# A change to a kernel

A Trainium2 kernel in raw Bass. Each change is traced through the code before it is run; then its result is given, and at the end why.

## The inputs

From the reference program:

~~~python
kernel_name = 'mk_seq_preln_d2_jaxref_r8_2b0eb3'
~~~

The reference program's inputs, by name, type and shape:

~~~text
L0_attn_x: float32 [4, 1024, 128]
L0_attn_ln1_g: float32 [128]
L0_attn_ln1_b: float32 [128]
L0_attn_Wq: float32 [128, 1024]
L0_attn_bq: float32 [1024]
L0_attn_Wk: float32 [128, 1024]
L0_attn_bk: float32 [1024]
L0_attn_Wv: float32 [128, 1024]
L0_attn_bv: float32 [1024]
L0_attn_Wg: float32 [128, 1024]
L0_attn_bg: float32 [1024]
L0_attn_decay_logit: float32 [16]
L0_attn_Wo: float32 [1024, 128]
L0_attn_bo: float32 [128]
L0_attn_ln2_g: float32 [128]
L0_attn_ln2_b: float32 [128]
L0_attn_W1: float32 [128, 512]
L0_attn_b1: float32 [512]
L0_attn_W2: float32 [512, 128]
L0_attn_b2: float32 [128]
L0_ffn_Wg: float32 [128, 16]
L0_ffn_bg: float32 [16]
L0_ffn_bias: float32 [16]
L0_ffn_W1: float32 [16, 128, 256]
L0_ffn_b1: float32 [16, 256]
L0_ffn_W2: float32 [16, 256, 128]
L0_ffn_b2: float32 [16, 128]
L1_attn_Wq: float32 [128, 128]
L1_attn_bq: float32 [128]
L1_attn_Wk: float32 [128, 128]
L1_attn_bk: float32 [128]
L1_attn_Wv: float32 [128, 128]
L1_attn_bv: float32 [128]
L1_attn_Wo: float32 [128, 128]
L1_attn_bo: float32 [128]
L1_ffn_Wq: float32 [128, 128]
L1_ffn_bq: float32 [128]
L1_ffn_Wk: float32 [128, 128]
L1_ffn_bk: float32 [128]
L1_ffn_Wv: float32 [128, 128]
L1_ffn_bv: float32 [128]
L1_ffn_Wo: float32 [128, 128]
L1_ffn_bo: float32 [128]
L1_ffn_Wg: float32 [128, 8]
L1_ffn_bg: float32 [8]
L1_ffn_W1: float32 [8, 128, 512]
L1_ffn_b1: float32 [8, 512]
L1_ffn_W2: float32 [8, 512, 128]
L1_ffn_b2: float32 [8, 128]
L1_ffn_g1: float32 [128]
L1_ffn_be1: float32 [128]
L1_ffn_g2: float32 [128]
L1_ffn_be2: float32 [128]
~~~

## The kernel

This version passes the check below. Parts that the changes do not touch are left out, as marked.

~~~python
import numpy as np
import concourse.bass as bass
from concourse import mybir
from contextlib import ExitStack, contextmanager
F32 = mybir.dt.float32
F32R = mybir.dt.float32r
U32 = mybir.dt.uint32
ALU = mybir.AluOpType
ACT = mybir.ActivationFunctionType
AX = mybir.AxisListType
B, L, D = 4, 1024, 128
P = 128
NT = L // P
HALF = 512
NH = L // HALF
TPH = HALF // P
CH = 16 * 64 // P
FF = 512 // P
HEADS, DH = 16, 8
# ... lines 20 to 39 stand in the diff
CONSTS, at = {}, 0
for name, n in (("iota", P), ("iota128", B * NT), ("keep", 16 * B * NT), ("before", P), ("ones", P),
# ... lines 42 to 46 left out
def stage(nc, *names):
    with ExitStack() as ctx:
        sems = [ctx.enter_context(nc.semaphore(n)) for n in names]
# ... lines 50 to 52 left out
        first = 0
        for n in range(1, len(numbers) + 1):
            if n == len(numbers) or numbers[n] != numbers[n - 1] + 1:
                nc.gpsimd.sem_clear(range(numbers[first], numbers[n - 1] + 1))
                first = n
        nc.all_engine_barrier()
def chain(eng, sem):
    done = [0]
    def link(ins):
        done[0] += 1
        ins.then_inc(sem, 1)
        eng.wait_ge(sem, done[0])
    return link
NORM = ("step", "var_ready", "std_ready", "tile_ready", "turned", "y_copied")
def norm_vector(dve, t, sems, src, dst, twice=None, row_gain=None, row_shift=None):
    step, var_ready, std_ready, tile_ready = sems[:4]
    link = chain(dve, step)
    ways = 1 if twice is None else 2
    var, std, rstd, tmp = (t[k][:, 0:ways, :] for k in ("var", "std", "rstd", "tmp"))
    for i in range(NT):
        last = dve.bn_stats(t["stats"][:, i, :], src[:, i, :])
    link(last)
    for i in range(NT):
        last = dve.bn_aggr(t["mv"][:, i, :], t["stats"][:, i, :])
    link(last)
    last = dve.tensor_scalar(t["var"][:, 0, :], t["mv"][:, :, 1], EPS, None, ALU.add)
    if twice is not None:
        last = dve.tensor_scalar(t["var"][:, 1, :], t["mv"][:, :, 1], 1 + EPS, EPS * EPS, ALU.mult, ALU.add)
# ... lines 81 to 87 left out
    for way, to in ((1, twice), (0, dst)):
        if to is None:
            continue
        for i in range(NT):
            last = dve.tensor_scalar(to[:, i, :], src[:, i, :], t["mv"][:, i, 0:1], t["rstd"][:, way, i:i + 1],
# ... lines 93 to 102 left out
def norm_scalar_copy(act, t, sems, dst_t, gain=None, shift=None, bank0=0):
    turned, y_copied = sems[4:6]
    for h in range(NH):
        act.wait_ge(turned, TPH * (h + 1))
        out, bank = dst_t[:, h * HALF:(h + 1) * HALF], t["psum"][:, bank0 + h, :]
# ... lines 108 to 115 left out
                     t["ident"][:, :]).then_inc(sems[4], 1)
# ... lines 117 to 127 left out
    with stage(nc, *NORM, "high", "w_high") as (block, *sems, high, w_high):
        @block.sync
        def _(sp):
            sp.wait_ge(t["first_loaded"], 16 * (FIRST_LOADS - 4))
        @block.vector
        def _(dve):
            norm_vector(dve, t, sems, t["x"](), t["xn"], twice=t["yn"])
            for i in range(4):
                dve.wait_ge(w_high, i + 1)
                dve.tensor_tensor(w.low[:, i, :], t["ffh"][:, i, :], w.high[:, i, :].bitcast(F32),
                                  ALU.subtract)
            take_low_inputs(dve, t, high)
        @block.scalar
        def _(act):
            norm_scalar_root(act, t, sems, 2)
            act.wait_ge(t["weights_loaded"], 16 * 4)
            for i in range(4):
                act.activation(w.high[:, i, :], t["ffh"][:, i, :], ACT.Copy).then_inc(w_high, 1)
            norm_scalar_copy(act, t, sems, t["y_f"], t["col"]("ln1_g"), t["col"]("ln1_b"))
            split_inputs(act, t, sems, high)
        @block.tensor
        def _(pe):
            norm_tensor(pe, t, sems, t["yn"])
def recurrence(nc, t, w):
    units = [(c, h) for c in range(CH) for h in range(NH)]
    NB, LAG, BANKS = 3, 2, 6
    psum, col = t["psum"], t["col"]
# ... lines 155 to 197 left out
            norm_scalar_copy(act, t, sems, t["y_t"], col("ln2_g"), col("ln2_b"))
# ... lines 199 to 236 left out
    psum, col = t["psum"], t["col"]
# ... lines 238 to 266 left out
        def _(pool):
            link = chain(pool, x_step)
            link(pool.tensor_tensor(t["x"](), t["x"](), t["x2"][:, :, :], ALU.add))
            link(pool.tensor_tensor(t["x"](), t["x"](), t["row"]("b2"), ALU.add))
# ... lines 271 to 281 left out
    lg, mx, ix, sel, wt, tmp = (t[k] for k in ("lg", "mx8", "ix8", "sel", "wt", "tmp2"))
# ... lines 283 to 291 left out
        last = dve.max(mx[:, i, :], lg[:, i, :])
    link(last)
    for i in range(B * NT):
        last = dve.max_index(ix[:, i, :], mx[:, i, :], lg[:, i, :])
# ... lines 296 to 308 left out
    psum, T, TE = t["psum"], B * NT, B * NT * E
# ... lines 310 to 316 left out
        def _(act):
            act.wait_ge(to_exp, 1)
            if layer:
                act.activation(lg[:, :, :], lg[:, :, :], ACT.Exp).then_inc(exped, 1)
            else:
                act.activation(t["tmp2"][:, :, 1], t["tmp2"][:, :, 0], ACT.Exp).then_inc(exped, 1)
        @block.tensor
        def _(pe):
            pe.wait_ge(both_ready, 1)
            both_flat = both[:, :, :].rearrange("p t e -> p (t e)")
            pe.matmul(psum[:, 0, 0:TE], t["before"][:, :], both_flat, start=True, stop=True)
            pe.matmul(psum[:, 1, 0:TE], t["ones"][:, :], both_flat, start=True, stop=True).then_inc(counted, 1)
# ... lines 329 to 365 left out
    psum, T = t["psum"], B * NT
    sel, hi, lo, G = t["sel"], t["hi"], t["lo"], INV
# ... lines 368 to 398 left out
        def _(pe):
            for n in range(pairs):
                if n % G == 0:
                    pe.wait_ge(lo_ready, n // G + 1)
                pe.wait_ge(hi_ready, n + 1)
                last = pe.matmul(psum[:, 2, 0:tiles], t["lo_hot"][:, (n // G) % 2, n % G, :],
                                 t["hi_hot"][:, n % (2 * G), 0:tiles], start=(n == 0), stop=(n == pairs - 1))
                last.then_inc(used, 1)
def expert_tiles(nc, t, it, KT, F, func):
    psum, W1, W2, B1 = t["psum"], 0, F * P, 2 * F * P
    B2 = B1 + F
    NX, NST = PLACES, 3
    with stage(nc, "indices", "staged", "turned", "x_ready", "hidden", "activated", "y_done", "y_ready") as \
# ... lines 412 to 472 left out
        def _(act):
            for i in range(KT):
                act.wait_ge(hidden, i + 1)
                if i >= 2:
                    act.wait_ge(y_done, i - 1)
                for f in range(F):
                    act.activation(t["hid"][:, i % 2, f, :], psum[:, 2 + i % 2, f * P:(f + 1) * P], func,
                                   bias=t["stage"][:, i % NST, B1 + f:B1 + f + 1]).then_inc(activated, 1)
# ... lines 481 to 497 left out
                dve.tensor_copy(t["stage"][:, i % NST, :], t["ew"][:, bass.ds(e, 1), :]
                                .rearrange("p a c -> p (a c)")).then_inc(staged, 1)
# ... lines 500 to 521 left out
def gate_logits(nc, t, w, layer, b, E, src, row_gain=None, row_shift=None):
    with stage(nc, *NORM, "done", "logit_step", "stored") as (block, *sems, done, logit_step, stored):
        @block.sync
        def _(sp):
            sp.wait_ge(sems[3], NT)
            sp.dma_start(t["n_rows"][bass.ds(b * L, L), :].rearrange("(i p) d -> p i d", p=P),
                         t["xn"][:, :, :]).then_inc(stored, 16)
            sp.wait_ge(stored, 16)
        if layer == 1:
            @block.gpsimd
            def _(pool):
                pool.wait_ge(sems[3], NT)
                pool.tensor_copy(t["n_view"](), t["xn"][:, :, :])
        @block.scalar
        def _(act):
            norm_scalar_root(act, t, sems)
            norm_scalar_copy(act, t, sems, t["y_t"])
        @block.tensor
        def _(pe):
            norm_tensor(pe, t, sems, t["xn"])
            for i in range(NT):
                pe.wait_ge(sems[5], i // TPH + 1)
                last = pe.matmul(t["psum"][:, 2, i * E:(i + 1) * E], t["y_t"][:, i * P:(i + 1) * P],
                                 w.gate[layer][:, 0:E], start=True, stop=True)
            last.then_inc(done, 1)
        @block.vector
        def _(dve):
# ... lines 549 to 551 left out
            dve.tensor_tensor(v, t["psum"][:, 2, 0:NT * E].rearrange("p (t e) -> p t e", e=E),
                              t["grow"](f"moe{layer}_bg", E), ALU.add).then_inc(logit_step, 1)
# ... lines 554 to 556 left out
def finish(nc, t, b):
    xn, x2, x = t["xn"], t["x2"], t["x"]
    with stage(nc, *NORM, "copied", "mixed", "fetched", "added") as (block, *sems, copied, mixed, fetched, added):
# ... lines 560 to 569 left out
        def _(act):
            norm_scalar_root(act, t, sems)
        @block.vector
        def _(dve):
            combine(dve, t, b, copied, mixed, lambda i, n: xn[:, i:i + n, :], t["n_view"])
            norm_vector(dve, t, sems, xn, x2, row_gain=t["row"]("g2"), row_shift=t["row"]("be2"))
            dve.wait_ge(sems[3], NT)
            for h in range(NH):
                dve.tensor_tensor(x(h * TPH, TPH), x(h * TPH, TPH), x2[:, h * TPH:(h + 1) * TPH, :],
                                  ALU.add).then_inc(added, 1)
def attention_inputs(nc, t, w, layer, a, b):
    psum, col = t["psum"], t["col"]
    wq, wk, wqr, wkr, wv, wo = w.att[layer]
    jobs = [(k, h) for k in range(2) for h in range(NH)]
# ... lines 584 to 600 stand in the diff
        def _(pe):
            norm_tensor(pe, t, sems, t["xn"], 6)
# ... lines 603 to 609 left out
            for i in range(NT):
                last = pe.matmul(psum[:, 4 + i // TPH, (i % TPH) * P:(i % TPH + 1) * P], t["y_t"][:, i * P:(i + 1) * P],
                                 wv, start=True, stop=True)
                if i % TPH == TPH - 1:
                    last.then_inc(v_done, 1)
        @block.vector
        def _(dve):
# ... lines 617 to 619 left out
            for n, (k, h) in enumerate(jobs):
# ... lines 621 to 623 left out
                if n >= 2:
                    dve.wait_ge(summed, n - 1)
                    dve.wait_ge(low, n - 1)
                dve.scalar_tensor_tensor(a["ra"][:, n % 2, :], psum[:, 2 * (n % 2), :], col(f"att{layer}_b{name}"),
                                         t["cos"][:, s], ALU.add, ALU.mult).then_inc(rot_a, 1)
                dve.wait_ge(proj_done, 2 * n + 2)
                dve.scalar_tensor_tensor(a["rb"][:, n % 2, :], psum[:, 2 * (n % 2) + 1, :],
                                         col(f"att{layer}_b{name}r"), t["sin"][:, s],
                                         ALU.add, ALU.mult).then_inc(rot_used, 1)
                dve.wait_ge(rot_a, n + 1)
                dve.wait_ge(rot_used, n + 1)
                dve.tensor_tensor(a["rot"][:, n % 2, :], a["ra"][:, n % 2, :], a["rb"][:, n % 2, :],
                                  ALU.add).then_inc(summed, 1)
# ... lines 637 to 644 stand in the diff
                k, h = jobs[n]
# ... lines 646 to 652 stand in the diff
            pool.tensor_tensor(t["sum"](), (t["x"]() if layer == 0 else t["xn"][:, :, :]),
                               t["row"](f"att{layer}_bo"), ALU.add)
# ... lines 655 to 657 left out
        def _(act):
            norm_scalar_root(act, t, sems)
            norm_scalar_copy(act, t, sems, t["y_t"], bank0=6)
# ... lines 661 to 926 stand in the diff
        def sb(name, shape, dt=F32, where=ctx):
            names[name] = names.get(name, 0) + 1
            return where.enter_context(nc.sbuf_tensor(f"{name}_{names[name]}", shape, dt))
        t = {}
        t["psum"] = ctx.enter_context(nc.psum_tensor("psum", [P, 8, HALF], F32))
        for name in ("xn", "x2"):
            t[name] = sb(name, [P, NT, D])
        x_all, n_all = sb("x_all", [P, B * NT, D]), sb("n_all", [P, B * NT, D])
        t["y_t"] = sb("y_t", [P, L])
# ... lines 936 to 946 stand in the diff
            t[name] = sb(name, [P, 2, NT])
        t["col"] = lambda name, i=0: cols[:, COLS[name][0] + i:COLS[name][0] + i + 1]
# ... lines 949 to 951 left out
        att = sb("att", [P, 2, 6, P])
        w.att = [[att[:, i, k, :] for k in range(6)] for i in range(2)]
        gate_w = sb("gate_w", [P, 2, 16])
        w.gate = [gate_w[:, i, :] for i in range(2)]
        t["wt"], t["w_now"] = sb("wt", [P, B * NT, 2]), sb("w_now", [P, NT, 2])
# ... lines 957 to 963 stand in the diff
        def view(tiles, b):
            return lambda i=0, n=NT: tiles[:, bass.ds(b * NT + i, n), :]
        x_v = x_in.rearrange("b (i p) d -> p (b i) d", p=P)
        with stage(nc, "loaded") as (block, loaded):
            @block.sync
            def _(sp):
                for to, of in ((x_all[:, 0:NT, :], x_v[:, 0:NT, :]), (cols[:, :], cols_in), (t["ident"][:, :], ident_in)):
                    sp.dma_start(to, of).then_inc(loaded, 16)
                sp.wait_ge(loaded, 48)
            @block.scalar
            def _(act):
                act.wait_ge(loaded, 48)
                lo, hi = COLS["decay"]
                act.activation(t["decay"][:, :], cols[:, lo:hi], ACT.Sigmoid)
# ... lines 978 to 981 left out
        def load_experts(layer):
            nc.sync.dma_start(t["ew"][:, :, :], (moe0_in, moe1_in)[layer]).then_inc(t["moe_loaded"], 16)
        room_for_experts(16, 2)
        with ExitStack() as scope:
# ... lines 986 to 991 left out
            t["yn"], t["y_f"] = sb("yn", [P, NT, D], where=scope), sb("y_f", [P, L], where=scope)
            t["y_high"], t["y_low"] = (sb(n, [P, L], F32R, where=scope) for n in ("y_high", "y_low"))
# ... lines 994 to 1000 stand in the diff
            load_experts(0)
# ... lines 1002 to 1007 left out
        def mixture(layer, E, F, func, rounds, KT, prepare):
            W, tiles, T = 2 * F * P + F + D, rounds * KT, B * NT
            with ExitStack() as scope:
# ... lines 1011 to 1024 left out
                t["stage"] = sb("stage", [P, 3, W], where=scope)
                t["hi"], t["lo"] = sb("hi", [P, T, 2], where=scope), sb("lo", [P, T, 2], where=scope)
# ... lines 1027 to 1040 left out
                for eng in (nc.vector, nc.tensor, nc.gpsimd):
                    eng.wait_ge(t["moe_loaded"], 32 * (layer + 1))
# ... lines 1043 to 1054 left out
                def _(sp):
                    fetch(sp, t, 0, fetched)
                    sp.wait_ge(fetched, 16)
        mixture(0, 16, 2, ACT.Relu, 4, 20, lambda b: gate_logits(nc, t, w, 0, b, 16, t["x"]()))
        experts.close()
# ... lines 1060 to 1066 stand in the diff
                    for name in ("qh", "ql", "kh", "kl"):
# ... lines 1068 to 1070 left out
                    with stage(nc, "loaded") as (block, loaded):
                        @block.sync
                        def _(sp):
# ... lines 1074 to 1098 stand in the diff
                lambda b: gate_logits(nc, t, w, 1, b, 8, t["n_view"](), t["row"]("g1"), t["row"]("be1")))
        experts.close()
        with ExitStack() as scope:
# ... lines 1102 to 1105 left out
            nc.sync.wait_ge(t["out_stored"], 16 * NH * B)
def layout(i):
# ... lines 1108 to 1114 left out
    def put(name, a):
        c[:, COLS[name][0]:COLS[name][1]] = a
# ... lines 1117 to 1122 left out
    for k, name in enumerate(("L1_attn_", "L1_ffn_")):
# ... lines 1124 to 1130 stand in the diff
    row = np.stack([i[rows[n]] for n in ROWS])
    gates = np.zeros((len(GATES), 16), np.float32)
    gates[0], gates[1], gates[2, 0:8] = i["L0_ffn_bg"], i["L0_ffn_bias"], i["L1_ffn_bg"]
# ... lines 1134 to 1141 stand in the diff
        att.append(np.stack([wq, wk, swap(wq), swap(wk), wv, wo], 1))
    gate_w = np.zeros((P, 2, 16), np.float32)
# ... lines 1144 to 1152 left out
    def expert_weights(name):
        w1, w2, b1, b2 = (i[name + n] for n in ("W1", "W2", "b1", "b2"))
        e = w1.shape[0]
        return np.concatenate([
            w1.transpose(1, 0, 2), np.reshape(np.reshape(w2, (e, -1, P, D)).transpose(2, 0, 1, 3), (P, e, -1)),
            np.reshape(b1, (e, -1, P)).transpose(2, 0, 1), np.broadcast_to(b2[None], (P, e, D))], 2)
# ... lines 1159 to 1165 stand in the diff
        "att": np.stack(att, 1), "gate": gate_w, "consts": consts,
# ... lines 1167 to 1178 left out
~~~

## The check

Each version is built for the chip and then run in the instruction-level simulator with its race detector on. The run must end, and the outputs must be finite and agree with the reference within bounds. A version can fail by a data race, a semaphore race, a deadlock, NaN or inf, wrong values, a read of memory that it has not written, or a refusal by the build. The simulator fills memory that was never written with NaN and refuses most reads of bytes that still belong to an earlier tile.

## Change 1, to the kernel above

~~~diff
--- before.py
+++ after.py
@@ -20,20 +20,22 @@
 GH = 4
 NG = HEADS // GH
 GR = GH * DH
-VW = 32
+VW = DH + 1
+ROWS_QK = 3 * DH
+PART_STORES = 6
 EPS = 1e-5
 COLS, at = {}, 0
 for name, n in (("ln1_g", 1), ("ln1_b", 1), ("bq", CH), ("bk", CH), ("bv", CH), ("bg", CH), ("decay", CH),
                 ("ln2_g", 1), ("ln2_b", 1), ("b1", FF),
                 ("att0_bq", 1), ("att0_bk", 1), ("att0_bqr", 1), ("att0_bkr", 1),
-                ("att1_bq", 1), ("att1_bk", 1), ("att1_bqr", 1), ("att1_bkr", 1), ("head_mask", GH)):
+                ("att1_bq", 1), ("att1_bk", 1), ("att1_bqr", 1), ("att1_bkr", 1)):
     COLS[name] = (at, at + n)
     at += n
 NCOLS = at
 ROWS = {name: i for i, name in enumerate(("bo", "b2", "att0_bv", "att0_bo", "att1_bv", "att1_bo",
                                           "g1", "be1", "g2", "be2"))}
 GATES = {name: i for i, name in enumerate(("moe0_bg", "moe0_bias", "moe1_bg"))}
-FIRST_LOADS = 13
+FIRST_LOADS = 12
 INV = 8
 PLACES = 8
 SLOT_TILES = 80
@@ -584,17 +586,17 @@
     with stage(nc, *NORM, "proj_done", "rot_used", "summed", "high", "low", "v_done", "rot_a", "fetched",
                "copied", "mixed") as \
             (block, *sems, proj_done, rot_used, summed, high, low, v_done, rot_a, fetched, copied, mixed):
-        stored, before = t["parts_stored"], b * 64 + (1 + 64 * B * layer)
+        stored, before = t["parts_stored"], PART_STORES * 16 * (B * layer + b)
         @block.sync
         def _(sp):
             if layer == 0:
                 sp.wait_ge(mixed, 2 * NT)
                 fetch(sp, t, (b + 1) % B, fetched)
-            for k, (hi, lo) in enumerate((("qh", "ql"), ("kh", "kl"))):
-                sp.wait_ge(high, NH * (k + 1))
-                sp.dma_start(t["parts"][bass.ds(b, 1), 2 * k, :, :], a[hi][:, :].bitcast(F32)).then_inc(stored, 16)
-                sp.wait_ge(low, NH * (k + 1))
-                sp.dma_start(t["parts"][bass.ds(b, 1), 2 * k + 1, :, :], a[lo][:, :].bitcast(F32)).then_inc(stored, 16)
+            for k, (first, second, third) in enumerate((("qh", "qh", "ql"), ("kh", "kl", "kh"))):
+                for i, part in enumerate((first, second, third)):
+                    sp.wait_ge(low if part in ("ql", "kl") else high, NH * (k + 1))
+                    sp.dma_start(t["parts"][b, k, :, i * DH:(i + 1) * DH, :],
+                                 a[part][:, :].bitcast(F32)).then_inc(stored, 16)
             if layer == 0:
                 sp.wait_ge(fetched, 16)
         @block.tensor
@@ -637,8 +639,9 @@
             for h in range(NH):
                 dve.wait_ge(v_done, h + 1)
                 bias = t["rows"][:, ROWS[f"att{layer}_bv"]:ROWS[f"att{layer}_bv"] + 1, :].to_broadcast([P, TPH, D])
-                dve.tensor_tensor(t["v_all"][:, bass.ds(b * NT + h * TPH, TPH), :],
-                                  psum[:, 4 + h, :].rearrange("p (i d) -> p i d", d=D), bias, ALU.add)
+                dve.tensor_tensor(t["v_ext"][:, b * NT + h * TPH:b * NT + (h + 1) * TPH, :, 0:DH],
+                                  psum[:, 4 + h, :].rearrange("p (i h d) -> p i h d", i=TPH, d=DH),
+                                  bias.rearrange("p i (h d) -> p i h d", d=DH), ALU.add)
         @block.gpsimd
         def _(pool):
             def take_low(n):
@@ -646,7 +649,8 @@
                 s = slice(h * HALF, (h + 1) * HALF)
                 hi, lo = ((a["qh"], a["ql"]), (a["kh"], a["kl"]))[k]
                 pool.wait_ge(high, n + 1)
-                pool.wait_ge(stored, before)
+                if before:
+                    pool.wait_ge(stored, before)
                 pool.tensor_tensor(lo[:, s], a["rot"][:, n % 2, :], hi[:, s].bitcast(F32),
                                   ALU.subtract).then_inc(low, 1)
             pool.wait_ge(sems[3], NT)
@@ -661,266 +665,241 @@
             for n, (k, h) in enumerate(jobs):
                 s = slice(h * HALF, (h + 1) * HALF)
                 act.wait_ge(summed, n + 1)
-                act.wait_ge(stored, before)
+                if before:
+                    act.wait_ge(stored, before)
                 act.activation((a["qh"], a["kh"])[k][:, s], a["rot"][:, n % 2, :], ACT.Copy).then_inc(high, 1)
 UN = GH * NT
-NKF = 2
-NP = 8
+NKF = 4
+NP = 3 * GH
 S_BANK, NS = 0, 3
-M_BANK, NM = 3, 3
-O_BANK = 6
-MAX_UNITS = 30
-def load_group(sp, t, a, b, g, place, sem):
-    r = slice(g * GR, (g + 1) * GR)
-    for i, (q, k) in enumerate(((0, 2), (0, 3), (1, 2))):
-        rows = slice(i * GR, (i + 1) * GR)
-        sp.dma_start(a["qs"][rows, g, :].bitcast(F32), t["parts"][bass.ds(b, 1), q, r, :]).then_inc(sem, 16)
-        sp.dma_start(a["kf"][rows, place, :].bitcast(F32), t["parts"][bass.ds(b, 1), k, r, :]).then_inc(sem, 16)
-def mask_group(pool, t, a, g, place, masked):
-    for j in range(GH):
-        pool.tensor_scalar(a["kp"][:, g, j, :], a["kf"][:, place, :].bitcast(F32),
-                           t["col"]("head_mask", j), 1.0, ALU.mult, ALU.mult).then_inc(masked, 1)
-def score_for_maximum(pe, a, bank, g, u, h):
-    j, i = divmod(u, NT)
-    return pe.matmul(bank, a["qs"][:, g, i * P:(i + 1) * P], a["kp"][:, g, j, h * HALF:(h + 1) * HALF],
-                     start=True, stop=True)
-def subtract_maxima(dve, t, a, g, turned):
-    return dve.tensor_tensor(a["qs"][3 * GR:P, g, :].rearrange("p (i c) -> p i c", c=P),
-                             turned.unsqueeze(1).to_broadcast([UN, NT, P]), t["neg_diag"][3 * GR:P, :, :], ALU.mult)
-def attention_start(nc, t, layer, a):
+M_BANK, NM = 3, 2
+O_BANK = 7
+STEPS = NH * NT
+LEAD = 40
+GROUPS = B * NG
+def fill_plan():
+    plan = [[] for _ in range(GROUPS * STEPS + 8)]
+    first = [("max", *divmod(u, UN)) for u in range(LEAD)]
+    first.insert(UN, ("turn_max", 0, 0))
+    for u in range(LEAD, GROUPS * UN):
+        s = (u - LEAD) // 2
+        plan[s].append(("max", *divmod(u, UN)))
+    for g in range(GROUPS):
+        if g:
+            plan[STEPS * g - 3].append(("turn_max", g, 0))
+        for h in range(NH):
+            plan[STEPS * g + NT * (h + 1) + 1].append(("turn_out", g, h))
+        if g % NG == NG - 1:
+            s = STEPS * (g + 1)
+            plan[s + 3] += [("turn_o", g // NG, h) for h in range(NH)]
+            plan[s + 5] += [("project", g // NG, h) for h in range(NH)]
+    return first, plan
+def attention(nc, t, w, layer, a):
     psum = t["psum"]
-    with stage(nc, "loaded0", "loaded1", "loaded2", "cleared", "masked", "filled", "used", "merged", "turned") as \
-            (block, loaded0, loaded1, loaded2, cleared, masked, filled, used, merged, turned):
-        loaded = (loaded0, loaded1, loaded2)
+    first, plan = fill_plan()
+    fills = first + [f for at in plan for f in at]
+    number = {f: n for n, f in enumerate(fills)}
+    by_act = [f[0] == "turn_o" for f in fills]
+    nsteps = GROUPS * STEPS
+    heads = ((2, 0), (3, 1))
+    units = [j for _ in range(NT) for step in range(2) for j in heads[step]]
+    def place(u):
+        return u // GH, units[u]
+    with stage(nc, "loaded0", "loaded1", "loaded2", "loaded3", "row0", "row1", "cleared", "filled", "used", "turned",
+               "scored", "exped", "weighed", "out_copied", "recip", "o_copied") as \
+            (block, loaded0, loaded1, loaded2, loaded3, row0, row1, cleared, filled, used, turned,
+             scored, exped, weighed, out_copied, recip, o_copied):
+        loaded, row = (loaded0, loaded1, loaded2, loaded3), (row0, row1)
+        PIECES = 2 * GH
+        @block.gpsimd
+        def _(pool):
+            pool.memset(a["ks"][:, :, :].bitcast(F32), -1.0).then_inc(cleared, 1)
         @block.sync
         def _(sp):
-            sp.wait_ge(t["parts_stored"], 1 + 64 * B * (layer + 1))
+            def load(g):
+                if g >= NKF:
+                    sp.wait_ge(scored, GH * STEPS * (g - NKF + 1))
+                b, h0, n = g // NG, (g % NG) * GH, g % NKF
+                for k, to in enumerate((a["qs"], a["ks"])):
+                    for j in range(GH):
+                        sp.dma_start(to[GR * j:GR * j + ROWS_QK, n, :].bitcast(F32), t["parts"][b, k, h0 + j, :, :])\
+                            .then_inc(loaded[n], 16)
+            def store_maxima(g):
+                sp.wait_ge(turned, g + 1)
+                for j in range(GH):
+                    r = GR * j + ROWS_QK
+                    sp.dma_start(a["qs"][r:r + 1, g % NKF, :].bitcast(F32).rearrange("r (i c) -> r i c", c=P),
+                                 a["m_row"][NT * j:NT * (j + 1), g % 2, :].bitcast(F32)).then_inc(row[g % 2], 16)
+            sp.wait_ge(t["parts_stored"], PART_STORES * 16 * B * (layer + 1))
+            sp.wait_ge(cleared, 1)
             for g in range(3):
-                if g >= NKF:
-                    sp.wait_ge(masked, GH * (g - NKF + 1))
-                load_group(sp, t, a, 0, g, g % NKF, loaded[g])
-        @block.gpsimd
-        def _(pool):
-            pool.wait_ge(t["parts_stored"], 1 + 64 * B * (layer + 1))
-            link = chain(pool, cleared)
-            for n in range(NKF):
-                link(pool.memset(a["kf"][3 * GR:P, n, :].bitcast(F32), 1.0))
-            link(pool.memset(a["qs"][3 * GR:P, 0, :].bitcast(F32), 0.0))
-            for g in range(3):
-                pool.wait_ge(loaded[g], 96)
-                mask_group(pool, t, a, g, g % NKF, masked)
-        @block.tensor
-        def _(pe):
-            pe.wait_ge(loaded[0], 96)
-            pe.wait_ge(cleared, NKF + 1)
-            for n in range(UN * NH):
-                u, h = divmod(n, NH)
-                if u % NT == 0 and h == 0:
-                    pe.wait_ge(masked, u // NT + 1)
-                if n >= NM:
-                    pe.wait_ge(used, n - NM + 1)
-                score_for_maximum(pe, a, psum[:, M_BANK + n % NM, :], 0, u, h).then_inc(filled, 1)
-            pe.wait_ge(merged, 1)
-            pe.transpose(psum[0:UN, M_BANK, 0:P], a["mx"][:, 0, :], t["ident"][:, :]).then_inc(turned, 1)
-        @block.vector
-        def _(dve):
-            dve.wait_ge(t["parts_stored"], 1 + 64 * B * (layer + 1))
-            dve.memset(a["v"][:, :, :, DH:DH + 1], 1.0)
-            dve.memset(a["v"][:, :, :, DH + 1:VW], 0.0)
-            for g in range(1, NG):
-                dve.memset(a["qs"][3 * GR:P, g, :].bitcast(F32), 0.0)
-            for n in range(UN * NH):
-                dve.wait_ge(filled, n + 1)
-                dve.tensor_reduce(a["mh"][:, n // NH, n % NH:n % NH + 1], psum[:, M_BANK + n % NM, :],
-                                  AX.X, ALU.max).then_inc(used, 1)
-            dve.wait_ge(used, UN * NH)
-            dve.tensor_reduce(a["mx"][:, 0, :], a["mh"][:, :, :], AX.X, ALU.max).then_inc(merged, 1)
-            dve.wait_ge(turned, 1)
-            subtract_maxima(dve, t, a, 0, psum[0:UN, M_BANK, 0:P])
-def attention(nc, t, w, layer, a, b):
-    psum = t["psum"]
-    fills, per_group = [], []
-    for g in range(NG):
-        at_unit = {u: [] for u in range(UN + 1)}
-        for u in range(UN):
-            at_unit[u] += [("max", g + 1, *divmod(n, NH)) for n in range(NH * UN)
-                           if n * MAX_UNITS // (NH * UN) == u]
-            if u == UN - 1:
-                at_unit[u].append(("turn_max", g + 1, 0, 0))
-            if u == UN - 1 and g >= 1:
-                at_unit[u] += [("turn_out", g - 1, 0, h) for h in range(NH)]
-        if g == NG - 1:
-            at_unit[UN] += [("turn_out", g, 0, h) for h in range(NH)]
-        per_group.append(at_unit)
-        for u in range(UN + 1):
-            fills += at_unit[u]
-    with stage(nc, "loaded0", "loaded1", "loaded2", "loaded3", "cleared", "masked", "v_set", "filled", "used",
-               "merged", "ext_set", "scored", "exped", "weighed", "out_copied", "recip", "o_turned", "o_copied",
-               "y_done") as \
-            (block, loaded0, loaded1, loaded2, loaded3, cleared, masked, v_set, filled, used,
-             merged, ext_set, scored, exped, weighed, out_copied, recip, o_turned, o_copied, y_done):
-        loaded = (loaded0, loaded1, loaded2, loaded3)
-        ahead = [(b, NG - 1)] + [((b + 1) % B, g) for g in range(NG - 1)]
-        @block.sync
-        def _(sp):
-            for m, (seq, g) in enumerate(ahead):
-                if m:
-                    sp.wait_ge(scored, NH * UN * m)
-                if m >= NKF:
-                    sp.wait_ge(masked, GH * (m - NKF + 1))
-                load_group(sp, t, a, seq, g, m % NKF, loaded[m])
-        @block.gpsimd
-        def _(pool):
-            pool.tensor_copy(a["v"][:, :, :, 0:DH],
-                             t["v_all"][:, bass.ds(b * NT, NT), :].rearrange("p i (h d) -> p i h d", d=DH))\
-                .then_inc(v_set, 1)
-            pool.wait_ge(v_set, 1)
-            for m, (seq, g) in enumerate(ahead):
-                if m:
-                    pool.wait_ge(scored, NH * UN * m)
-                    pool.wait_ge(masked, GH * m)
-                pool.memset(a["qs"][3 * GR:P, g, :].bitcast(F32), 0.0).then_inc(cleared, 1)
-                pool.wait_ge(cleared, m + 1)
-                pool.wait_ge(loaded[m], 96)
-                mask_group(pool, t, a, g, m % NKF, masked)
+                load(g)
+            for g in range(GROUPS):
+                store_maxima(g)
+                if g + 3 < GROUPS:
+                    load(g + 3)
         @block.tensor
         def _(pe):
             made = [0]
-            def fill(kind, g, u, h):
-                n = made[0]
-                made[0] += 1
-                bank = psum[:, M_BANK + n % NM, :]
+            def ring(n):
                 if n >= NM:
-                    pe.wait_ge(used, n - NM + 1)
+                    m = n - NM
+                    if by_act[m]:
+                        pe.wait_ge(o_copied, sum(by_act[:m + 1]))
+                    else:
+                        pe.wait_ge(used, m + 1 - sum(by_act[:m + 1]))
+                return M_BANK + 2 * (n % NM)
+            def fill(f, parts=(0, 1)):
+                kind, g, u = f
+                n = number[f]
+                if parts[0] == 0:
+                    assert made[0] == n
+                    made[0] += 1
+                    bank = ring(n)
+                else:
+                    bank = M_BANK + 2 * (n % NM)
                 if kind == "max":
-                    m = g - (NG - 1)
-                    if m >= 0 and (u, h) == (0, 0):
-                        pe.wait_ge(loaded[m], 96)
-                        pe.wait_ge(cleared, m + 1)
-                    if m >= 0 and u % NT == 0 and h == 0:
-                        pe.wait_ge(masked, GH * m + u // NT + 1)
-                    score_for_maximum(pe, a, bank, g % NG, u, h).then_inc(filled, 1)
+                    i, j = place(u)
+                    if u == 0 and parts[0] == 0:
+                        pe.wait_ge(loaded[g % NKF], 16 * 2 * GH * (g // NKF + 1))
+                    for h in parts:
+                        r = slice(GR * j, GR * j + ROWS_QK)
+                        last = pe.matmul(psum[:, bank + h, :], a["qs"][r, g % NKF, i * P:(i + 1) * P],
+                                         a["ks"][r, g % NKF, h * HALF:(h + 1) * HALF], start=True, stop=True)
+                    if parts[-1] == 1:
+                        last.then_inc(filled, 1)
                 elif kind == "turn_max":
-                    pe.wait_ge(merged, g)
-                    pe.transpose(bank[0:UN, 0:P], a["mx"][:, g % 2, :], t["ident"][:, :]).then_inc(filled, 1)
+                    done = number["max", g, UN - 1] + 1
+                    pe.wait_ge(used, done - sum(by_act[:done]))
+                    pe.transpose(psum[0:UN, bank, 0:P], a["mx"][:, g % 2, :], t["ident"][:, :]).then_inc(filled, 1)
+                elif kind == "turn_out":
+                    pe.wait_ge(out_copied, NH * g + u + 1)
+                    for i in range(TPH):
+                        last = pe.transpose(psum[:, bank, i * P:(i + 1) * P], a["o_raw"][:, u, i * P:(i + 1) * P],
+                                            t["ident"][:, :])
+                    last.then_inc(filled, 1)
+                elif kind == "turn_o":
+                    done = number["turn_out", NG * g + NG - 1, u] + 1
+                    pe.wait_ge(used, done - sum(by_act[:done]))
+                    for i in range(TPH):
+                        last = pe.transpose(psum[:, bank, i * P:(i + 1) * P], a["o"][:, u * TPH + i, :], t["ident"][:, :])
+                    last.then_inc(filled, 1)
                 else:
-                    pe.wait_ge(out_copied, g + 1 + (h if g == NG - 1 else 0))
+                    pe.wait_ge(o_copied, NH * g + u + 1)
                     for i in range(TPH):
-                        q = (h * TPH + i) * P
-                        last = pe.transpose(bank[:, i * P:(i + 1) * P], a["o_raw"][:, q:q + P], t["ident"][:, :])
+                        c = (u * TPH + i) * P
+                        last = pe.matmul(psum[:, bank, i * P:(i + 1) * P], t["y_t"][:, c:c + P], w.att[layer][5],
+                                         start=True, stop=True)
                     last.then_inc(filled, 1)
-            def score(g, u, h):
-                i, j = divmod(u, GH)
-                n = NH * (UN * g + u) + h
-                if (u, h) == (0, 0) and g:
-                    pe.wait_ge(ext_set, g)
+            def score(s, j):
+                g, (h, i) = s // STEPS, divmod(s % STEPS, NT)
+                n = GH * s + j
+                if s % STEPS == 0 and j == 0:
+                    pe.wait_ge(row[g % 2], 16 * GH * (g // 2 + 1))
                 if n >= NS:
                     pe.wait_ge(exped, n - NS + 1)
-                pe.matmul(psum[:, S_BANK + n % NS, :], a["kp"][:, g, j, i * P:(i + 1) * P],
-                          a["qs"][:, g, h * HALF:(h + 1) * HALF], start=True, stop=True).then_inc(scored, 1)
-            def weigh(k):
-                g, (i, h) = k // (NT * NH), divmod(k % (NT * NH), NH)
-                pe.wait_ge(exped, NH * (UN * g + GH * (i + 1)))
-                if (i, h) == (0, 0):
-                    if g:
-                        pe.wait_ge(out_copied, g)
-                    else:
-                        pe.wait_ge(v_set, 1)
+                r = slice(GR * j, GR * j + ROWS_QK + 1)
+                pe.matmul(psum[:, S_BANK + n % NS, :], a["ks"][r, g % NKF, i * P:(i + 1) * P],
+                          a["qs"][r, g % NKF, h * HALF:(h + 1) * HALF], start=True, stop=True).then_inc(scored, 1)
+            def weigh(s):
+                g, (h, i) = s // STEPS, divmod(s % STEPS, NT)
+                b, h0 = g // NG, (g % NG) * GH
+                pe.wait_ge(exped, GH * (s + 1))
+                if i == 0 and (g or h):
+                    pe.wait_ge(out_copied, NH * g + h)
                 for j in range(GH):
-                    slot = (GH * i + j) % NP
-                    last = pe.matmul(psum[GR * j:GR * j + VW, O_BANK + h, :], a["v"][:, i, GH * g + j, :],
-                                     a["p"][:, slot, h * HALF:(h + 1) * HALF], start=(i == 0), stop=(i == NT - 1))
+                    last = pe.matmul(psum[GR * j:GR * j + VW, O_BANK, :], t["v_ext"][:, b * NT + i, h0 + j, :],
+                                     a["p"][:, (GH * s + j) % NP, :], start=(i == 0), stop=(i == NT - 1))
                 last.then_inc(weighed, 1)
-            for g in range(NG):
-                for u in range(UN):
-                    todo = list(per_group[g][u])
-                    for h in range(NH):
-                        score(g, u, h)
-                        if todo:
-                            fill(*todo.pop(0))
-                    n = UN * g + u
-                    if n % 2 and n >= GH + 1:
-                        weigh((n - GH - 1) // 2)
-                    for f in todo:
-                        fill(*f)
-                    n = UN * g + u
-            for k in range(NG * NT * NH - 2, NG * NT * NH):
-                weigh(k)
-            for f in per_group[NG - 1][UN]:
-                fill(*f)
-            for i in range(NT):
-                pe.wait_ge(used, len(fills) - NH + i // TPH + 1)
-                pe.transpose(psum[:, S_BANK + i // TPH, (i % TPH) * P:(i % TPH + 1) * P], a["o"][:, i, :],
-                             t["ident"][:, :]).then_inc(o_turned, 1)
-            for i in range(NT):
-                pe.wait_ge(o_copied, i // TPH + 1)
-                last = pe.matmul(psum[:, M_BANK + i // TPH, (i % TPH) * P:(i % TPH + 1) * P], t["y_t"][:, i * P:(i + 1) * P],
-                                 w.att[layer][5], start=True, stop=True)
-                if i % TPH == TPH - 1:
-                    last.then_inc(y_done, 1)
+            for f in first:
+                fill(f)
+            for s in range(nsteps):
+                todo = list(plan[s])
+                one = todo.pop(0) if todo and todo[0][0] == "max" else None
+                two = todo.pop(0) if todo and todo[0][0] == "max" else None
+                score(s, 0)
+                if one:
+                    fill(one, (0,))
+                score(s, 1)
+                if one:
+                    fill(one, (1,))
+                score(s, 2)
+                if s:
+                    weigh(s - 1)
+                if two:
+                    fill(two, (0,))
+                score(s, 3)
+                if two:
+                    fill(two, (1,))
+                for f in todo:
+                    fill(f)
+            weigh(nsteps - 1)
+            for at in plan[nsteps:]:
+                for f in at:
+                    fill(f)
         @block.scalar
         def _(act):
-            def copy_out(g):
-                act.wait_ge(weighed, NT * NH * (g + 1))
-                if g >= 1:
-                    act.wait_ge(filled, fills.index(("turn_out", g - 1, 0, NH - 1)) + 1)
-                act.activation(a["o_raw"][:, :], psum[:, O_BANK:O_BANK + 2, :].rearrange("p a d -> p (a d)"),
-                               ACT.Copy).then_inc(out_copied, 1)
-            for g in range(NG):
-                for u in range(UN):
-                    n = UN * g + u
-                    if u == GH and g >= 1:
-                        copy_out(g - 1)
-                    if n >= NP:
-                        act.wait_ge(weighed, NH * ((n - NP) // GH + 1))
-                    for h in range(NH):
-                        act.wait_ge(scored, NH * n + h + 1)
-                        act.activation(a["p"][:, n % NP, h * HALF:(h + 1) * HALF],
-                                       psum[:, S_BANK + (NH * n + h) % NS, :],
-                                       ACT.Exp, scale=DH ** -0.5).then_inc(exped, 1)
-            act.wait_ge(filled, fills.index(("turn_out", NG - 2, 0, NH - 1)) + 1)
-            for h in range(NH):
-                act.wait_ge(weighed, NT * NH * NG - NH + h + 1)
-                act.activation(a["o_raw"][:, h * HALF:(h + 1) * HALF], psum[:, O_BANK + h, :],
-                               ACT.Copy).then_inc(out_copied, 1)
-            for h in range(NH):
-                act.wait_ge(o_turned, TPH * (h + 1))
-                act.activation(t["y_t"][:, h * HALF:(h + 1) * HALF], psum[:, S_BANK + h, :], ACT.Copy)\
-                    .then_inc(o_copied, 1)
+            def copy_out(g, h):
+                act.wait_ge(weighed, STEPS * g + NT * (h + 1))
+                if g:
+                    act.wait_ge(filled, number["turn_out", g - 1, h] + 1)
+                act.activation(a["o_raw"][:, h, :], psum[:, O_BANK, :], ACT.Copy).then_inc(out_copied, 1)
+            def copy_o(b):
+                for h in range(NH):
+                    act.wait_ge(filled, number["turn_o", b, h] + 1)
+                    bank = M_BANK + 2 * (number["turn_o", b, h] % NM)
+                    act.activation(t["y_t"][:, h * HALF:(h + 1) * HALF], psum[:, bank, :], ACT.Copy)\
+                        .then_inc(o_copied, 1)
+            for s in range(nsteps):
+                for j in range(GH):
+                    n = GH * s + j
+                    if j == 0 and s >= NP // GH:
+                        act.wait_ge(weighed, s - NP // GH + 1)
+                    act.wait_ge(scored, n + 1)
+                    act.activation(a["p"][:, n % NP, :], psum[:, S_BANK + n % NS, :], ACT.Exp, scale=DH ** -0.5)\
+                        .then_inc(exped, 1)
+                    if j == 2 and s and s % NT == 0:
+                        copy_out((s - 1) // STEPS, (s - 1) % STEPS // NT)
+                if s % (NG * STEPS) == 4 and s > STEPS:
+                    copy_o(s // (NG * STEPS) - 1)
+            copy_out(GROUPS - 1, NH - 1)
+            copy_o(B - 1)
         @block.vector
         def _(dve):
-            recips = 0
-            for n, (kind, g, u, h) in enumerate(fills):
-                bank = psum[:, M_BANK + n % NM, :]
+            dve.memset(psum[:, O_BANK, :], 0.0).then_inc(recip, 1)
+            recips = 1
+            for n, (kind, g, u) in enumerate(fills):
+                bank = M_BANK + 2 * (n % NM)
+                if kind == "turn_o":
+                    continue
                 dve.wait_ge(filled, n + 1)
                 if kind == "max":
-                    if (u, h) == (0, 0) and g >= 2:
-                        dve.wait_ge(merged, g - 1)
-                    dve.tensor_reduce(a["mh"][:, u, h:h + 1], bank, AX.X, ALU.max).then_inc(used, 1)
-                    if (u, h) == (UN - 1, NH - 1):
-                        dve.wait_ge(used, n + 1)
-                        dve.tensor_reduce(a["mx"][:, g % 2, :], a["mh"][:, :, :], AX.X, ALU.max).then_inc(merged, 1)
+                    i, j = place(u)
+                    c = NT * j + i
+                    dve.tensor_reduce(a["mx"][:, g % 2, c:c + 1], psum[:, bank:bank + 2, :].rearrange("p a d -> p (a d)"),
+                                      AX.X, ALU.max).then_inc(used, 1)
                 elif kind == "turn_max":
-                    dve.wait_ge(used, n)
-                    subtract_maxima(dve, t, a, g % NG, bank[0:UN, 0:P]).then_inc(ext_set, 1)
-                    dve.wait_ge(ext_set, g)
+                    if g >= 2:
+                        dve.wait_ge(row[g % 2], 16 * GH * (g // 2))
+                    dve.tensor_copy(a["m_row"][:, g % 2, :], psum[0:UN, bank, 0:P]).then_inc(turned, 1)
+                    dve.wait_ge(turned, g + 1)
                     dve.sem_inc(used, 1)
-                else:
-                    out = bank.rearrange("p (i j c) -> p i j c", i=TPH, j=GH)
+                elif kind == "turn_out":
+                    out = psum[:, bank, :].rearrange("p (i j c) -> p i j c", i=TPH, j=GH)
                     recips += 1
                     dve.reciprocal(a["rs"][:, recips % 2, :, :], out[:, :, :, DH]).then_inc(recip, 1)
                     dve.wait_ge(recip, recips)
-                    o = a["o"][:, h * TPH:(h + 1) * TPH, g * GR:(g + 1) * GR].rearrange("p i (j c) -> p i j c", c=DH)
+                    o = a["o"][:, u * TPH:(u + 1) * TPH, (g % NG) * GR:(g % NG + 1) * GR]\
+                        .rearrange("p i (j c) -> p i j c", c=DH)
                     dve.tensor_tensor(o, out[:, :, :, 0:DH],
                                       a["rs"][:, recips % 2, :, :].unsqueeze(3).to_broadcast([P, TPH, GH, DH]),
                                       ALU.mult).then_inc(used, 1)
-            for h in range(NH):
-                dve.wait_ge(y_done, h + 1)
-                dve.tensor_tensor(t["sum"](h * TPH, TPH), psum[:, M_BANK + h, :].rearrange("p (a d) -> p a d", d=D),
-                                  t["sum"](h * TPH, TPH), ALU.add)
+                else:
+                    v = a["sum"][g](u * TPH, TPH)
+                    dve.tensor_tensor(v, psum[:, bank, :].rearrange("p (a d) -> p a d", d=D), v, ALU.add).then_inc(used, 1)
 class Weights:
     pass
-def build(nc, x_in, cols_in, rows_in, gates_in, ident_in, cos_in, sin_in, diag_in, w0_in, wo_in, w1_in, w2_in,
+def build(nc, x_in, cols_in, rows_in, gates_in, ident_in, cos_in, sin_in, w0_in, wo_in, w1_in, w2_in,
           att_in, gate_in, consts_in, moe0_in, moe1_in, out):
     with ExitStack() as ctx:
         names = {}
@@ -936,11 +915,10 @@
         cols, rows, gates = sb("cols", [P, NCOLS]), sb("rows", [P, len(ROWS), D]), sb("gates", [P, len(GATES), 16])
         t["rows"] = rows
         t["ident"] = sb("ident", [P, P])
-        t["parts"] = nc.dram_tensor("qk_parts", [B, 4, P, L], F32).ap()
+        t["parts"] = nc.dram_tensor("qk_parts", [B, 2, HEADS, ROWS_QK, L], F32).ap()
         t["moe_loaded"] = ctx.enter_context(nc.semaphore("moe_loaded"))
         t["weights_loaded"] = ctx.enter_context(nc.semaphore("weights_loaded"))
         t["first_loaded"] = ctx.enter_context(nc.semaphore("first_loaded"))
-        t["neg_diag"] = sb("neg_diag", [P, NT, P])
         t["decay"] = sb("decay", [P, CH])
         t["stats"], t["mv"] = sb("stats", [P, NT, 6]), sb("mv", [P, NT, 2])
         for name in ("var", "std", "rstd", "tmp"):
@@ -957,7 +935,6 @@
         t["n_rows"] = nc.dram_tensor("n_rows", [B * L, D], F32).ap()
         t["answers"] = nc.dram_tensor("answers", [2 * B * L + SLOT_TILES * P, D], F32).ap()
         t["parts_stored"], t["out_stored"] = (ctx.enter_context(nc.semaphore(n)) for n in ("parts_stored", "out_stored"))
-        nc.sync.sem_inc(t["parts_stored"], 1)
         t["gathered"], t["scattered"] = ([ctx.enter_context(nc.semaphore(f"{n}{i}")) for i in range(PLACES)]
                                          for n in ("gathered", "scattered"))
         t["gathers"], t["scatters"] = [0] * PLACES, [0] * PLACES
@@ -994,7 +971,7 @@
             loads = [(t["ffh"][:, i, :], w0_in[i]) for i in range(4)]
             loads += [(wo[:, :, :], wo_in), (w.w1[:, :], w1_in), (w.w2[:, :, :], w2_in)]
             loads += [(x_all[:, NT:B * NT, :], x_v[:, NT:B * NT, :]), (rows[:, :, :], rows_in), (gates[:, :, :], gates_in),
-                      (t["neg_diag"][3 * GR:P, :, :], diag_in), (att[:, :, :, :], att_in), (gate_w[:, :, :], gate_in)]
+                      (att[:, :, :, :], att_in), (gate_w[:, :, :], gate_in)]
             assert len(loads) == FIRST_LOADS and FF == 4 and L == CH * P
             for n, (to, of) in enumerate(loads):
                 nc.sync.dma_start(to, of).then_inc(t["weights_loaded" if n < 4 else "first_loaded"], 16)
@@ -1060,7 +1037,7 @@
         for layer in range(2):
             with ExitStack() as scope:
                 a = {}
-                t["v_all"] = sb("v_all", [P, B * NT, D], where=scope)
+                t["v_ext"] = sb("v_ext", [P, B * NT, HEADS, VW], where=scope)
                 target = (x_all, n_all)[layer]
                 with ExitStack() as inner:
                     t["cos"], t["sin"] = sb("cos", [P, L], where=inner), sb("sin", [P, L], where=inner)
@@ -1074,25 +1051,24 @@
                             sp.dma_start(t["cos"][:, :], cos_in).then_inc(loaded, 16)
                             sp.dma_start(t["sin"][:, :], sin_in).then_inc(loaded, 16)
                             sp.wait_ge(loaded, 32)
+                        @block.gpsimd
+                        def _(pool):
+                            pool.memset(t["v_ext"][:, :, :, DH:VW], 1.0)
                     if layer == 0:
                         fetch_first(inner)
-                    with nc.Fori(0, B) as b:
+                    for b in range(B):
                         t["x"], t["sum"] = view(x_all, b), view(target, b)
                         attention_inputs(nc, t, w, layer, a, b)
-                a["v"] = sb("v_ext", [P, NT, HEADS, VW], where=scope)
-                a["qs"] = sb("qs", [P, NG, L], F32R, where=scope)
-                a["kf"] = sb("kf", [P, NKF, L], F32R, where=scope)
-                a["kp"] = sb("kp", [P, NG, GH, L], F32R, where=scope)
-                a["p"] = sb("p", [P, NP, L], where=scope)
-                a["o_raw"] = sb("o_raw", [P, L], where=scope)
+                a["qs"] = sb("qs", [P, NKF, L], F32R, where=scope)
+                a["ks"] = sb("ks", [P, NKF, L], F32R, where=scope)
+                a["p"] = sb("p", [P, NP, HALF], where=scope)
+                a["o_raw"] = sb("o_raw", [P, NH, HALF], where=scope)
                 a["o"] = t["x2"]
-                a["mh"] = sb("mh", [P, UN, NH], where=scope)
                 a["mx"] = sb("mx", [P, 2, UN], where=scope)
+                a["m_row"] = sb("m_row", [UN, 2, P], F32R, where=scope)
                 a["rs"] = sb("rs", [P, 2, TPH, GH], where=scope)
-                attention_start(nc, t, layer, a)
-                with nc.Fori(0, B) as b:
-                    t["sum"] = view(target, b)
-                    attention(nc, t, w, layer, a, b)
+                a["sum"] = [view(target, b) for b in range(B)]
+                attention(nc, t, w, layer, a)
         room_for_experts(8, 4)
         load_experts(1)
         mixture(1, 8, 4, ACT.Gelu, 3, 24,
@@ -1124,7 +1100,6 @@
         for n in "qk":
             put(f"att{k}_b{n}", cols(i[f"{name}b{n}"]))
             put(f"att{k}_b{n}r", cols(swap(i[f"{name}b{n}"])))
-    put("head_mask", (r[:, None] % GR // DH == np.arange(GH)[None]).astype(np.float32))
     rows = {"bo": "L0_attn_bo", "b2": "L0_attn_b2", "att0_bv": "L1_attn_bv", "att0_bo": "L1_attn_bo",
             "att1_bv": "L1_ffn_bv", "att1_bo": "L1_ffn_bo", "g1": "L1_ffn_g1", "be1": "L1_ffn_be1",
             "g2": "L1_ffn_g2", "be2": "L1_ffn_be2"}
@@ -1134,8 +1109,6 @@
     inv = (1.0 / np.float32(10000.0) ** (np.arange(0, DH, 2, dtype=np.float32) / np.float32(DH))).astype(np.float32)
     angle = (np.arange(L, dtype=np.float32)[None] * inv[r % (DH // 2)][:, None]).astype(np.float32)
     sign = np.where(r % DH < DH // 2, -1, 1).astype(np.float32)[:, None]
-    diag = np.zeros((GR, NT, P), np.float32)
-    diag[np.arange(GR), np.arange(GR) % NT, :] = -1.0
     att = []
     for wq, wk, wv, wo in ((i["L1_attn_Wq"].T, i["L1_attn_Wk"].T, i["L1_attn_Wv"].T, i["L1_attn_Wo"].T),
                            (i["L1_ffn_Wq"], i["L1_ffn_Wk"], i["L1_ffn_Wv"], i["L1_ffn_Wo"])):
@@ -1159,7 +1132,7 @@
     arrays = {
         "x": i["L0_attn_x"], "cols": c, "rows": np.broadcast_to(row[None], (P, *row.shape)),
         "gates": np.broadcast_to(gates[None], (P, *gates.shape)), "ident": np.eye(P, dtype=np.float32),
-        "cos": np.cos(angle), "sin": np.sin(angle) * sign, "diag": diag,
+        "cos": np.cos(angle), "sin": np.sin(angle) * sign,
         "w0": np.stack([i["L0_attn_W" + n] for n in "qkvg"]),
         "wo": np.reshape(i["L0_attn_Wo"], (CH, P, D)).transpose(1, 0, 2), "w1": i["L0_attn_W1"],
         "w2": np.reshape(i["L0_attn_W2"], (FF, P, D)).transpose(1, 0, 2),
~~~

### Trace

1. The diff, hunk by hunk.
   - Constants: `VW` 32→9, `ROWS_QK = 24`, `PART_STORES = 6`, `FIRST_LOADS` 12, `head_mask` dropped.
   - `attention_inputs`, sync: six stores per sequence into `parts[b, k, :, i*DH:(i+1)*DH, :]`, with a new `before`.
   - `attention_inputs`, vector: V goes to `v_ext[..., 0:DH]`. Pool and ScalarE wait on `stored` only `if before`.
   - `attention_start` and the old `attention` are removed. One `attention` covers all 16 groups: banks 0-2 scores, 3-6 a two-slot ring of bank pairs, 7 the output. Its semaphores include `filled`, `used`, `scored`, `exped`, `weighed`, `out_copied`, `o_copied`, `turned`, `row0/1` and `loaded0..3`.
   - `build`: `parts` reshaped, `neg_diag` and the initial `sem_inc` removed, Python loops in place of `Fori`, `ks` in place of `kf` and `kp`, smaller `p`, new `m_row`.
   - Host arrays: `diag` and `head_mask` removed.

2. Load counts. The `loads` list loses `neg_diag`, and `FIRST_LOADS` goes 13→12. The listed entries are 4 + 3 + 3 + 2 = 12, so the assert holds. `diag_in` leaves the `build` signature and `diag` leaves the host dictionary.

3. `parts_stored`. Each sequence adds 6 × 16 = 96. `before` is 0, 96, 192, 288 in layer 0 and 384 at the first sequence of layer 1. Attention in layer 0 waits for 96·4·1 = 384. Could increments of the current sequence satisfy the wait for earlier ones? The first new store follows `high` ≥ 2, and ScalarE raises `high` only after its own wait on `before`. Pool waits on `high` before it waits on `stored`. The waits are full totals, so this closes. The store pairs a [16, 8, 1024] DRAM pattern with a [128, 1024] SBUF pattern: equal counts in the same order. The Trainium skill does not say whether the builder insists on equal shapes, so a small build risk remains.

4. `v_ext`. GpSimd sets `[:, :, :, DH:VW]` to 1.0 in the earlier stage, and VectorE writes columns 0-7 for all 32 tiles over four sequences. Weigh's operand `v_ext[:, b*NT+i, h0+j, :]` is therefore fully written. The VectorE add has three free dims (4, 16, 8), matching on all three operands.

5. `ks` and `qs`. GpSimd fills `ks` with -1.0, and sync waits `cleared` before loading rows 32j..32j+23. Row 32j+24 keeps -1.0. `qs` row 32j+24 comes from `store_maxima(g)`, and score waits `row[g % 2]` for 64·(g//2+1), four DMAs of 16. Is slot `g % 4` reused too soon? `load(g)` for g ≥ 4 waits `scored` ≥ 64·(g-3), so groups up to g-4 are finished. `m_row` reuse is held by VectorE's `row` wait for g ≥ 2. Both close.

6. Operands and PSUM rules. Scores take 25 partitions starting at 0/32/64/96 for both operands, start positions the Trainium skill's tensor-engine page allows. The PSUM page warns that two row tiles must not write one bank at once. A score bank is reused after `exped` ≥ n-2, and the ring bank pairs after `used` or, behind a `turn_o`, `o_copied`, so no two such writes are open together. Bank 7 is memset by VectorE before its later `turned` work. Weigh(0) follows `turned`, the row DMA, score and exp, and the VectorE queue is FIFO. Rows that weigh does not write hold 0.0 for `copy_out`.

7. Fill plan in numbers. `nsteps` = 256. Max unit u ≥ 40 falls in `plan[(u-40)//2]`, so steps 0 to 235 carry two each (235 takes 510 and 511). `turn_max(g)` is in `plan[16g-3]`; the last max of group g is at step (32g+31-40)//2 = 16g-5, earlier. `turn_out(g,h)` is in `plan[16g+8(h+1)+1]`. For g = 3, `s = STEPS*(g+1)` = 64, so `turn_o(0,0)` and `turn_o(0,1)` are in `plan[67]` and the projections in `plan[69]`. The last index used is 261, below 264.

8. First trips. `first` holds 32 maxima, `turn_max 0`, then eight maxima of group 1. `load(0..2)` precedes all waits on `turned`. Score 0 waits `row0` ≥ 64; `store_maxima(0)` follows `turned` ≥ 1, which VectorE raises after fill 32. Step 0 runs. At step s with s % 8 == 0, ScalarE's `copy_out` sits after exp j = 2 and waits `weighed` ≥ s. TensorE issues `weigh(s-1)` after `score(s, 2)`, and that needs only `exped` ≥ 4s. No cycle there. The `p` ring waits `weighed` ≥ s-2, also met.

9. The other ScalarE wait is `copy_o`. Question: can TensorE need `o_copied` before ScalarE reaches the copy? At step 67 TensorE takes `one` = max 174 and `two` = max 175, then after `score(67, 3)` runs `for f in todo: fill(f)`, issuing both `turn_o` fills. Call their fill numbers N+2 and N+3, with N and N+1 the two maxima. No other kind falls on 67: turn_out is at 65 and 73, turn_max at 61 and 77.

10. Step 68 on TensorE. `plan[68]` is max 176 and 177, numbers N+4 and N+5. The order is `score(s, 0)`, then `fill(one, (0,))`, then `score(s, 1)`. `fill` calls `ring(N+4)`; `NM` = 2 gives m = N+2, the number of `turn_o(0,0)`. `by_act[m]` is true, so the line is `pe.wait_ge(o_copied, sum(by_act[:m + 1]))`, a wait for 1. `score(68, 1)` stands behind it in TensorE's program.

11. Step 68 on ScalarE. `copy_o` is called under `if s % (NG * STEPS) == 4 and s > STEPS`, with NG·STEPS = 64, so first at s = 68 (s = 4 is excluded). That `if` stands at the level of `for j in range(GH)`, so it follows all four exps of step 68. The j = 1 exp does `act.wait_ge(scored, n + 1)` with n = 273, hence 274, which only `score(68, 1)` supplies. After `score(68, 0)`, `scored` is 273.

12. The cycle: TensorE waits `o_copied` ≥ 1; only `copy_o(0)` raises it; ScalarE is held at `scored` ≥ 274; only TensorE's next score raises that. Could another line raise `o_copied`? It is incremented only in `copy_o`, and the stage starts it from its cleared value. Could slot parity differ? The slot is always two fills back, and exactly two `turn_o` fills end step 67, so the first fill of step 68 always reuses the slot of `turn_o(0,0)`. Timing cannot change this.

13. Remaining places. `project` also waits on `o_copied`, but comes later. At the tail, steps 256 and on contain no scores and `copy_o(B - 1)` follows the last `copy_out`, so no cycle arises there. Space shrinks: the 64 KiB per partition of `kp` is gone, and `v_ext` is 18 KiB against 16 KiB for `v_all`.

14. Weighing. The semaphores of loads, maxima and scores close, and steps 0 to 67 can run. The circular wait at step 68 of layer 0 is certain on every schedule. A build refusal over the store's shapes is the only earlier possibility, with little behind it. The forecast is a hang in `attention`, with TensorE on `o_copied` and ScalarE on `scored`.

Verdict before the run: it deadlocks (chance of passing: 4 in 100).

### Result

The version failed with a data race.

~~~text
RaceCondition: Single-core race (core 0)
WRITE(ks_1) without proper synchronization with prior op READ(kh_1) that updates parts_stored to 384, but this WRITE only waited on parts_stored >= 288. The prior op is SDMA packets on HWDGE queue of SP (qSPDynamicHW) engines 0,1,2,3,4,5,6,7,8,9,10,11,12,13,14,15 (#50 on engine 0).
Prior Instruction I-3779 :  SP DMACopy wait:S[high]>=4 out=[dt.float32@qk_parts_set+2768896:[[24576, 16], [1024, 8], [1, 1024]]] in=[dt.float32@kh_1_set:[[1024, 128], [1, 1], [1, 1024]]] queue=qSPDynamicHW mode=Copy oob_is_err=True cce_op=AluOpType.bypass single_packet=False ant_dge_precooked=False  update:S[parts_stored]+=16
Current Instruction I-3991 :  PL Memset out=[dt.float32@ks_1_set:[[4096, 128], [1, 4096]]] mode=Const constant=3212836864  update:S[cleared]++1
~~~

## Trying a fix

The message sets SP's `kh_1` read, whose increment brings `parts_stored` to 384, against Pool's memset of `ks_1`, which had waited only for 288. `kh` is closed with `inner`, so `ks` can take its bytes. Six stores per sequence give 96: 288 is Pool's `before` at b = 3, and 384 includes the last store. The stage ends without waiting for those stores, and the new `attention` puts the full-count wait on SP alone; the removed `attention_start` had it on Pool too. Pool must wait for the full count ahead of its memset. SP's loads have that wait; the writes of `p`, `mx` and `m_row` follow them. Separately, steps 10 to 12 found a cycle this race hid: `copy_o` must precede step 68's exps, right after step 67's `turn_o` fills.

~~~diff
--- before.py
+++ after.py
@@ -714,4 +714,5 @@
         @block.gpsimd
         def _(pool):
+            pool.wait_ge(t["parts_stored"], PART_STORES * 16 * B * (layer + 1))
             pool.memset(a["ks"][:, :, :].bitcast(F32), -1.0).then_inc(cleared, 1)
         @block.sync
@@ -861,5 +862,5 @@
                     if j == 2 and s and s % NT == 0:
                         copy_out((s - 1) // STEPS, (s - 1) % STEPS // NT)
-                if s % (NG * STEPS) == 4 and s > STEPS:
+                if s % (NG * STEPS) == 3 and s > STEPS:
                     copy_o(s // (NG * STEPS) - 1)
             copy_out(GROUPS - 1, NH - 1)
~~~

Pool's memset now follows all 384 increments in layer 0 and 768 in layer 1, and the stores do not depend on it. At step 67 ScalarE copies after its four exps; TensorE's `turn_o` fills need only `score(67, 3)` and VectorE's `used`, so `o_copied` rises before step 68 needs it. Steps 131 and 195 behave alike, and step 3 stays excluded. The remaining risk is a later race or a numerical fault not yet reached. Chance of passing: 83 in 100.

The patched version passed the check.

The pass shows that the race is gone and that all the scores and copies run through. No run had either hunk alone, and none was on a chip. The patch cures both faults; it gives up the memset's overlap with the last stores. "`copy_o` must precede step 68's exps" is too strict: `score(s, 0)` precedes the reusing fill, so a copy after the j = 0 exp would serve. Moving the `turn_o` fills in `fill_plan` is another place. That `kh` is closed with `inner` rests partly on left-out lines.

## Why change 1 failed

The deciding rule is on the Trainium skill's DMA page: only the full completion count shows that a DMA has finished. The engine barrier at a stage's end does not wait for DMAs queued on SP. Before the change, `attention_start` opened its Pool and VectorE blocks with `wait_ge(t["parts_stored"], 1 + 64 * B * (layer + 1))`, ahead of their memsets.

The second fault has a rule of program order: the copy that frees a ring slot has to stand, on its own engine, ahead of every wait that only work queued behind the slot's reuse can meet. The old `attention` turned `a["o"]` after its last score, so no exp could stand before that copy and wait for a later score.

A chip can be harmed by the race: a memset that overtakes the store's read would send -1.0 to `parts` as key data. That outcome was not run.

The trace in hindsight. Step 5 went wrong. It quoted the order "sync waits `cleared` before loading" and asked whether a slot is reused too soon, but never whose bytes the memset overwrites or what Pool had waited for. Step 3 had computed `before` up to 288 and the total of 384, and stopped at writes by the next sequence. Step 1 noted that `attention_start` goes, yet its Pool and VectorE waits on `parts_stored` were not listed. Those removed lines, beside a new Pool block without one, showed the gap. Step 14 was therefore wrong that only a build refusal could come earlier.

The cycle of steps 9 to 12 recounts correctly in the printed code, but the race stopped the run first, so the deadlock itself was not seen. The patched version lacks it: `== 3` puts `copy_o(0)` after the exps of step 67, and these need only scores issued before the `turn_o` fills.

To carry over. When a change removes a stage whose first lines wait for DMA stores, check that each engine writing newly allocated SBUF is still ordered after the full count of the stores that read the scope freed before it; a wait on another engine's queue that hands nothing on, or an engine barrier, does not cover a DMA in flight on SP's queue.
